# A change to a kernel

A Trainium2 kernel in raw Bass. Each change is traced through the code before it is run; then its result is given, and at the end why.

## The inputs

From the reference program:

~~~python
kernel_name = 'mk_adaln_d1_jaxref_r4_7e2388'
~~~

The reference program's inputs, by name, type and shape:

~~~text
L0_attn_query: float32 [4, 2048, 256]
L0_attn_Wq: float32 [256, 256]
L0_attn_Wk: float32 [256, 256]
L0_attn_Wv: float32 [256, 256]
L0_attn_Wo: float32 [256, 256]
L0_attn_lambda_q1: float32 [8]
L0_attn_lambda_k1: float32 [8]
L0_attn_lambda_q2: float32 [8]
L0_attn_lambda_k2: float32 [8]
L0_attn_subln_w: float32 [16]
L0_ffn_weight: float32 [256, 256]
L0_c: float32 [4, 256]
L0_wmod: float32 [256, 1536]
~~~

## The kernel

This version passes the check below. Parts that the changes do not touch are left out, as marked.

~~~python
from contextlib import ExitStack
import numpy as np
import concourse.bass as bass
from concourse import mybir
ALU = mybir.AluOpType
ACT = mybir.ActivationFunctionType
AX = mybir.AxisListType
F32 = mybir.dt.float32
BF16 = mybir.dt.bfloat16
P = 128
def wait_alone(eng, sem, value, passed):
    eng.wait_ge(sem, value)
    eng.sem_inc(passed, 1)
class Chain:
    def __init__(self, eng, sem, start, passed=None):
        self.eng, self.sem, self.start, self.count, self.passed = eng, sem, start, 0, passed
    def then(self, instruction):
        self.count += 1
        instruction.then_inc(self.sem, 1)
        self.eng.wait_ge(self.sem, self.start + self.count)
        if self.passed:
            self.eng.sem_inc(self.passed, 1)
def adaln_diff_attention(nc, x, wqT, wkT, wvT, woT, lq1, lk1, lq2, lk2, subln, wfT, cT, wmod, out):
    B, T, E = x.shape
    HD = lq1.shape[0]
    VD = 2 * HD
    NH = E // VD
    NS = 2 * NH
    NG = NS // 4
    CH = 512
    NC = T // CH
    NB = T // P
    BPC = CH // P
    EC = E // P
    PAIRS = 2
    SLOTS = 3
    PRING = 4
    LAG = 2
    VW = 32
    PARTS = 3
    UNITS = NC * NB
    BODY = 2 * UNITS
    SEGS = 2 * NC
    GP = NG // 2
    assert GP == NC
    QK_ROWS = [(0, 0), (0, 1), (1, 0), (1, 1), (0, 2), (2, 0)]
    KQ = HD * len(QK_ROWS)
    KS_ROWS = 64
    BOX = NC + 1
    HEADROOM = 20.0
    MAX_SLACK = 80.0
    MAX_SIZE = 256.0
    LAMBDA_INIT = float(0.8 - 0.6 * np.exp(-0.3 * 12))
    SCALING = float(np.float32(HD ** -0.5))
    EPS = 1e-5
    A_STEPS, E_STEPS = 8, 6
    STEP_UNITS = [NB * (n // 2) + (9, 13)[n % 2] for n in range(A_STEPS + E_STEPS)]
    M_STEPS = 8 + 1 + NC
    M_GROUPS = {3: [0, 1, 2], 4: [3, 4, 5], 5: [6, 7, 8], 6: [9, 10, 11]}
    M_UNITS = {NB * s + 10 + k: i for s, steps in M_GROUPS.items() for k, i in enumerate(steps)} | {NB * 6 + 14: 12}
    S_LINKS, E_LINKS, P_LINKS = 7, 6, 4
    M_LINKS = 2 + 4 + 8 + 1 + P_LINKS * NC
    GROUP_LOADS = 2 * 2 * len(QK_ROWS) + 2 + 1
    ROW_LOADS = 2 * 2 * len(QK_ROWS)
    EXACT_LOADS = (NG + 1) * ROW_LOADS + 1 + 2
    A_STORES = 4 + NG
    DMA = 16
    q_scr = nc.dram_tensor("q_scr", [B, PARTS, E, T], BF16, kind="Internal").ap()
    k_scr = nc.dram_tensor("k_scr", [B, PARTS, E, T], BF16, kind="Internal").ap()
    v_scr = nc.dram_tensor("v_scr", [B, NG, P, NB, 2 * VW], F32, kind="Internal").ap()
    m_scr = nc.dram_tensor("m_scr", [B, PARTS, NS, T], BF16, kind="Internal").ap()
    attn_scr = nc.dram_tensor("attn_scr", [B, E, T], F32, kind="Internal").ap()
    mod_scr = nc.dram_tensor("mod_scr", [B, 6, E], F32, kind="Internal").ap()
    with ExitStack() as ctx:
        def sb(name, shape, dt=F32):
            return ctx.enter_context(nc.sbuf_tensor(name, shape, dt))
        def sem(name):
            return ctx.enter_context(nc.semaphore(name))
# ... lines 79 to 88 left out
        gate_sign = sb("gate_sign", [B, E])
        w_sum = sb("w_sum", [P, 1])
        w_scale = sb("w_scale", [P, 1])
        w_half = sb("w_half", [P, 2])
        w_low = sb("w_low", [P, EC, E])
        lam_in = sb("lam_in", [P, 4, HD])
        lam_prod = sb("lam_prod", [P, 2, HD])
        lam_sum = sb("lam_sum", [P, 2])
        lam_exp = sb("lam_exp", [P, 2])
        coef = sb("coef", [P, 1])
        subln_sb = sb("subln_sb", [2 * 32, VD])
        keys = [sb(f"keys{i}", [P, PAIRS, T], BF16) for i in range(2)]
        queries = [sb(f"queries{i}", [P, PAIRS, T], BF16) for i in range(2)]
        values = [sb(f"values{i}", [P, NB, 2, VW]) for i in range(2)]
        probs = sb("probs", [P, PRING, PAIRS, 2, CH])
        seg_t = sb("seg_t", [P, CH // 32, 32])
        seg_r = sb("seg_r", [P, CH // 32])
        seg_rc = sb("seg_rc", [P, CH // 32])
        seg_w = sb("seg_w", [P, CH // 32, VD])
# ... lines 108 to 146 left out
        m_size = sb("m_size", [P, 4, EC])
        m_slack = sb("m_slack", [P, NB * NS])
        m_crit = sb("m_crit", [P, 3])
        m_worst = sb("m_worst", [1, 1])
        m_flag = sb("m_flag", [1, 1], mybir.dt.int32)
        m_cols = sb("m_cols", [P, NB, NS])
        m_rows = w_low[0:NS, :, :].rearrange("p c f -> p (c f)")
        m_parts = wmod_sb[0:NS, :, :].rearrange("p c f -> p (c f)").bitcast(BF16).rearrange("p (i t) -> p i t", i=PARTS)
        ps = ctx.enter_context(nc.psum_tensor("ps", [P, 8, 512], F32))
        slots = [ps[:, 2 * s:2 * s + 2, :] for s in range(SLOTS)]
        pv = ps[:, 6, :]
        aux = ps[:, 7, :]
        sp_passed, pool_passed, pe_passed, dve_passed = (sem(f"{e}_passed") for e in ("sp", "pool", "pe", "dve"))
        consts_set = sem("consts_set")
        ident_set = sem("ident_set")
        weights_loaded = sem("weights_loaded")
        small_loaded = sem("small_loaded")
        c_exp_done = sem("c_exp_done")
        start_chain = sem("start_chain")
        silu_done = sem("silu_done")
        mod_product = sem("mod_product")
# ... lines 168 to 213 left out
        m_stored = sem("m_stored")
        group_loaded = [sem(f"group_loaded{i}") for i in range(2)]
        scores_ready = sem("scores_ready")
        exp_done = sem("exp_done")
        pv_done = sem("pv_done")
        pv_read = sem("pv_read")
        s_chain = sem("s_chain")
# ... lines 221 to 227 left out
        def _(sp):
# ... lines 229 to 238 left out
            def inside(value, most, why):
                return nc.s_assert_within(value, 0, most, skip_runtime_bounds_check_because=why)
            def a_load(b, tc):
                sp.dma_start(a_x[:, :, :], x[bass.ds(b, 1), bass.ds(tc * CH, CH), :].rearrange("o (n p) e -> p (o n) e", p=P)).then_inc(a_loaded, DMA)
            def a_columns(b):
                for c in range(EC):
                    sp.dma_start(a_cols[:, :, c], mod_scr[bass.ds(b, 1), 0:2, c * P:(c + 1) * P].rearrange("o k p -> p (o k)"), allow_slow_non_contiguous=True).then_inc(a_cols_loaded, DMA)
            def a_store_qk(job, b, tc, i):
                wait_alone(sp, a_split, (job + 1) * 4 + i + 1, sp_passed)
                dst = (q_scr, k_scr)[i // 2]
                c = i % 2
                sp.dma_start(dst[bass.ds(b, 1), :, c * P:(c + 1) * P, bass.ds(tc * CH, CH)].rearrange("o s p t -> p (o s) t"),
                             a_parts[:, i, :, :]).then_inc(a_stored, DMA)
            def a_store_v(job, b, tc):
                sp.wait_ge(a_evacuated, (job + 1) * A_STEPS)
                for g in range(NG):
                    sp.dma_start(v_scr[bass.ds(b, 1), g, :, bass.ds(tc * BPC, BPC), :].rearrange("o p n w -> p (o n) w"),
                                 a_v[:, g, :, :, :].rearrange("p n h w -> p n (h w)")).then_inc(a_stored, DMA)
            def a_wait(jobs):
                wait_alone(sp, a_stored, (jobs + 1) * A_STORES * DMA, sp_passed)
            def e_loads(b, tc):
                for c in range(EC):
                    sp.dma_start(e_attn[:, c, :], attn_scr[bass.ds(b, 1), c * P:(c + 1) * P, bass.ds(tc * CH, CH)].rearrange("o p t -> p (o t)")).then_inc(e_loaded, DMA)
                sp.dma_start(e_x[:, :, :], x[bass.ds(b, 1), bass.ds(tc * CH, CH), :].rearrange("o (n p) e -> p (o n) e", p=P)).then_inc(e_loaded, DMA)
            def e_modulation(b):
                for c in range(EC):
                    sp.dma_start(e_cols[:, :, c], mod_scr[bass.ds(b, 1), 3:5, c * P:(c + 1) * P].rearrange("o k p -> p (o k)"), allow_slow_non_contiguous=True).then_inc(e_mod_loaded, DMA)
                for i, kind in enumerate((2, 5)):
                    sp.dma_start(e_gate[:, i, :], mod_scr[bass.ds(b, 1), kind, :].broadcast_to([P, E])).then_inc(e_mod_loaded, DMA)
            def e_store(job, b, tc):
                sp.wait_ge(e_evacuated, (job + 1) * E_STEPS)
                sp.dma_start(out[bass.ds(b, 1), bass.ds(tc * CH, CH), :].rearrange("o (n p) e -> p (o n) e", p=P), e_y[:, :, :]).then_inc(e_stored, DMA)
            def rows_of(b, g, buf, loaded):
                for half in range(2):
                    for r, (qp, kp) in enumerate(QK_ROWS):
                        at = 64 * half + HD * r
                        for tile, scr, part in ((queries[buf], q_scr, qp), (keys[buf], k_scr, kp)):
                            src = scr[bass.ds(b, 1), part, bass.ds(g * 4 * HD + half * 2 * HD, 2 * HD), :]
                            sp.dma_start(tile[at:at + HD, :, :], src.rearrange("o (s d) t -> d (o s) t", d=HD)).then_inc(loaded, DMA)
            def group_rows(b, g, buf):
                rows_of(b, g, buf, group_loaded[buf])
                src = v_scr[bass.ds(b, 1), bass.ds(g, 1), :, :, :]
                sp.dma_start(values[buf][:, :, :, :].rearrange("p n h w -> p n (h w)"),
                             src.rearrange("o u p n w -> p (o u n) w")).then_inc(group_loaded[buf], DMA)
            def maxima_rows(b, g, buf, loaded):
                for half in range(2):
                    at = 64 * half + KQ
                    src = m_scr[bass.ds(b, 1), :, bass.ds(g * 4 + half * 2, 2), :]
                    sp.dma_start(queries[buf][at:at + PARTS, :, :], src.rearrange("o i s t -> (o i) s t")).then_inc(loaded, DMA)
            def group_maxima(b, g, buf):
                maxima_rows(b, g, buf, group_loaded[buf])
            def m_store(b, done, value, stored):
                wait_alone(sp, done, value, sp_passed)
                sp.dma_start(m_scr[bass.ds(b, 1), :, :, :].rearrange("o i s t -> s (o i) t"), m_parts[:, :, :]).then_inc(stored, DMA)
# ... lines 293 to 308 left out
            group_maxima(0, 0, 0)
            exact_runs = sp.alloc_register("sp_exact_runs")
            sp.reg_mov(exact_runs, 0)
            with sp.Fori(0, B) as b:
                wait_alone(sp, m_flag_set, b + 1, sp_passed)
                exact = sp.value_load(m_flag[0:1, 0:1], min_val=0, max_val=1)
                with sp.If(exact > 0):
                    runs = sp.snap(exact_runs, min_val=0, max_val=B - 1)
                    wait_alone(sp, group_loaded[0], (b * GP + 1) * (GROUP_LOADS * DMA), sp_passed)
                    with sp.Fori(0, NG) as g:
                        rows_of(b, g, 0, m_rows_loaded)
                        wait_alone(sp, m_scores, (runs * NG + g + 1) * (4 * NB), sp_passed)
                    rows_of(b, 0, 0, m_rows_loaded)
                    m_store(b, exact_done, runs + 1, m_rows_loaded)
# ... lines 323 to 326 left out
                with sp.Fori(0, GP) as gp:
                    body = b * GP + gp
                    ejob = (body + (B - 1) * GP) % (B * GP)
                    after, before = (b + 1) % B, (b + B - 1) % B
                    group_rows(b, gp * 2 + 1, 1)
# ... lines 332 to 336 left out
                    for s in range(SEGS):
# ... lines 338 to 344 left out
                        if s == 6:
                            with sp.If(b < B - 1):
                                with sp.If(gp == GP - 1):
                                    m_store(after, m_done, b + 2, m_stored)
                                    sp.wait_ge(m_stored, (b + 2) * DMA)
                                    group_maxima(after, 0, 0)
                        if s == 7:
                            with sp.If(b > 0):
                                e_store(ejob, before, gp)
                            with sp.If(b < B - 1):
                                with sp.If(gp < GP - 1):
                                    a_load(after, inside(gp + 1, NC - 1, "inside If(gp < GP - 1)"))
                            with sp.If(b < B - 2):
                                with sp.If(gp == GP - 1):
                                    a_columns((b + 2) % B)
                                    a_load((b + 2) % B, 0)
                        sp.wait_ge(seg_done, body * SEGS + s + 1)
                        sp.dma_start(attn_scr[bass.ds(b, 1), bass.ds((gp * 2 + s // NC) * 32, 32), (s % NC) * CH:(s % NC + 1) * CH].rearrange("o p t -> p (o t)"),
                                     seg_o[:, :]).then_inc(seg_stored, DMA)
                        if s == NC:
                            with sp.If(gp < GP - 1):
                                sp.wait_ge(pv_done, body * BODY + UNITS)
                                g = inside(gp * 2 + 2, NG - 1, "inside If(gp < GP - 1)")
                                group_rows(b, g, 0)
                                group_maxima(b, g, 0)
                            with sp.If(b < B - 1):
                                a_wait(body + NC + 1)
                                with sp.If(gp == GP - 1):
                                    sp.wait_ge(pv_done, body * BODY + UNITS)
                                    group_rows(after, 0, 0)
                wait_alone(sp, seg_stored, (b + 1) * (GP * SEGS * DMA), sp_passed)
            e_modulation(B - 1)
            e_loads(B - 1, 0)
            with sp.Fori(0, NC) as tc:
                with sp.If(tc < NC - 1):
                    sp.wait_ge(e_evacuated, ((B - 1) * NC + tc) * E_STEPS + 2)
                    e_loads(B - 1, inside(tc + 1, NC - 1, "inside If(tc < NC - 1)"))
                e_store((B - 1) * NC + tc, B - 1, tc)
            sp.wait_ge(e_stored, (B * NC + 1) * DMA)
        @block.gpsimd
        def _(pool):
# ... lines 386 to 389 left out
            nc.gpsimd.affine_select(out=ident[:, :], in_=ident[:, :], compare_op=ALU.not_equal, fill=1.0, base=0,
                                    pattern=[[-1, P]], channel_multiplier=1).then_inc(ident_set, 1)
            for buf in range(2):
                nc.gpsimd.memset(keys[buf][:, :, :], 1.0).then_inc(consts_set, 1)
                nc.gpsimd.memset(queries[buf][:, :, :], 0.0).then_inc(consts_set, 1)
            nc.gpsimd.memset(head_mask[:, :], 1.0).then_inc(ident_set, 1)
            pool.wait_ge(ident_set, 3)
# ... lines 397 to 404 left out
            def a_power(job):
                pool.wait_ge(a_var, job + 1)
                nc.gpsimd.tensor_tensor(a_rstd[:, :], a_ve[:, :], neg_half[:, 0:BPC], ALU.pow).then_inc(a_rstd_done, 1)
            def a_split_parts(job, i):
                src = a_qk[:, i, :]
                link = Chain(pool, a_pool_chain, (job - NC) * 12 + i * 3, pool_passed)
                wait_alone(pool, a_evacuated, job * A_STEPS + 3 + i, pool_passed)
                if i == 0:
                    wait_alone(pool, a_stored, (job + 1) * A_STORES * DMA, pool_passed)
                link.then(nc.gpsimd.tensor_copy(a_parts[:, i, 0, :], src))
                link.then(nc.gpsimd.tensor_tensor(a_rest[:, :], src, a_parts[:, i, 0, :], ALU.subtract))
                link.then(nc.gpsimd.tensor_copy(a_parts[:, i, 1, :], a_rest[:, :]))
                nc.gpsimd.tensor_tensor(a_parts[:, i, 2, :], a_rest[:, :], a_parts[:, i, 1, :], ALU.subtract).then_inc(a_split, 1)
                wait_alone(pool, a_split, (job + 1) * 4 + i + 1, pool_passed)
            def a_split_with_scalar(job, i):
                src = a_qk[:, i, :]
                wait_alone(pool, a_head, job * 4 + i + 1, pool_passed)
                nc.gpsimd.tensor_tensor(a_rest[:, :], src, a_parts[:, i, 0, :], ALU.subtract).then_inc(a_rest_done, 1)
                wait_alone(pool, a_middle, job * 4 + i + 1, pool_passed)
                nc.gpsimd.tensor_tensor(a_parts[:, i, 2, :], a_rest[:, :], a_parts[:, i, 1, :], ALU.subtract).then_inc(a_split, 1)
                wait_alone(pool, a_split, (job + 1) * 4 + i + 1, pool_passed)
            def e_power(job):
                pool.wait_ge(e_var, job + 1)
                nc.gpsimd.tensor_tensor(e_rstd[:, :], e_ve[:, :], neg_half[:, 0:BPC], ALU.pow).then_inc(e_rstd_done, 1)
# ... lines 429 to 434 left out
            with pool.Fori(0, B) as b:
                with pool.Fori(0, GP) as gp:
                    body = b * GP + gp
                    ejob = (body + (B - 1) * GP) % (B * GP)
                    with pool.If(b < B - 1):
                        a_power(body + NC)
# ... lines 441 to 449 left out
                        nc.gpsimd.tensor_tensor(seg_rs[:, :], seg_ms[:, :], neg_half[0:64, :], ALU.pow).then_inc(seg_rs_done, 1)
            with pool.Fori(0, NC) as tc:
                e_power((B - 1) * NC + tc)
        @block.scalar
        def _(act):
            act.wait_ge(small_loaded, 6 * DMA)
            nc.scalar.activation(c_exp[:, :, :], c_sb[:, :, :], ACT.Exp, scale=-1.0).then_inc(c_exp_done, 1)
            act.wait_ge(lam_sum_done, 1)
            nc.scalar.activation(lam_exp[:, :], lam_sum[:, :], ACT.Exp).then_inc(lam_exp_done, 1)
            with act.Fori(0, NC) as tc:
                for i in range(4):
                    act.wait_ge(a_evacuated, tc * A_STEPS + 3 + i)
                    if i == 0:
                        act.wait_ge(a_stored, (tc + 1) * A_STORES * DMA)
                    nc.scalar.activation(a_parts[:, i, 0, :], a_qk[:, i, :], ACT.Copy).then_inc(a_head, 1)
                    act.wait_ge(a_rest_done, tc * 4 + i + 1)
                    nc.scalar.activation(a_parts[:, i, 1, :], a_rest[:, :], ACT.Copy).then_inc(a_middle, 1)
            with act.Fori(0, B * GP) as body:
                for n in range(2 * BODY):
                    u = n // PAIRS
                    act.wait_ge(scores_ready, body * (2 * BODY) + n + 1)
                    if n % PAIRS == 0 and u >= PRING:
                        act.wait_ge(pv_done, body * BODY + u - PRING + 1)
                    nc.scalar.activation(probs[:, u % PRING, n % PAIRS, :, :], slots[n % SLOTS], ACT.Exp).then_inc(exp_done, 1)
        @block.tensor
        def _(pe):
            pe.wait_ge(weights_loaded, 6 * DMA)
            pe.wait_ge(silu_done, 1)
            for k in range(3):
                for c in range(EC):
                    last = nc.tensor.matmul(ps[0:B, k, :], silu[:, c, :], wmod_sb[:, c, k * 512:(k + 1) * 512], start=(c == 0), stop=(c == EC - 1))
            last.then_inc(mod_product, 1)
            pe.wait_ge(w_sum_done, 1)
            pe.wait_ge(consts_set, 8)
            nc.tensor.matmul(ps[:, 3, 0:1], ones[:, :], w_sum[:, :], start=True, stop=True).then_inc(w_total, 1)
            pe.wait_ge(ident_set, 2)
            pe.wait_ge(setup_done, 1)
            def transposes(src, c, bank):
                for n in range(BPC):
                    last = nc.tensor.transpose(bank[:, n * P:(n + 1) * P], src[:, n, c * P:(c + 1) * P], ident[:, :])
                return last
            def token_products(hT, w, n0, bank):
                for n in range(n0, n0 + 2):
                    for c in range(EC):
                        last = nc.tensor.matmul(bank[:, (n - n0) * E:(n - n0 + 1) * E], hT[:, c, n * P:(n + 1) * P], w[:, c, :],
                                                start=(c == 0), stop=(c == EC - 1))
                return last
            def a_step(job, i, banks=(aux, aux)):
                bank = banks[i % 2]
                if i == 0:
                    pe.wait_ge(a_normed, job + 1)
                elif i <= 2 or banks[0] is banks[1]:
                    pe.wait_ge(a_evacuated, job * A_STEPS + i)
                else:
                    pe.wait_ge(a_evacuated, job * A_STEPS + i - 1)
                if i < 2:
                    last = transposes(normed, i, bank)
                elif i < 6:
                    w = (wq, wk)[(i - 2) // 2]
                    f = (i - 2) % 2
                    for c in range(EC):
                        last = nc.tensor.matmul(bank, w[:, c, f * P:(f + 1) * P], a_hT[:, c, :], start=(c == 0), stop=(c == EC - 1))
                else:
                    last = token_products(a_hT, wv, (i - 6) * 2, bank)
                last.then_inc(a_product, 1)
            def e_step(job, i, banks=(aux, aux)):
                bank = banks[i % 2]
                behind = 0 if banks[0] is banks[1] else 1
                if i == 0:
                    pe.wait_ge(e_loaded, (job + 1) * 3 * DMA)
                    pe.wait_ge(e_open, job + 1)
                elif i == 4:
                    pe.wait_ge(e_evacuated, job * E_STEPS + 4)
                elif i > behind:
                    pe.wait_ge(e_evacuated, job * E_STEPS + i - behind)
                if i < 2:
                    last = token_products(e_attn, wo, i * 2, bank)
                elif i < 4:
                    pe.wait_ge(e_normed, job + 1)
                    last = transposes(normed, i - 2, bank)
                else:
                    last = token_products(e_hT, wf, (i - 4) * 2, bank)
                last.then_inc(e_product, 1)
            def m_transposes(k):
                for n in range(BPC):
                    last = nc.tensor.transpose(aux[0:NS, n * P:(n + 1) * P], m_cols[:, k * BPC + n, :], ident[:, :])
                return last
            def m_step(m, i):
                if i == 0:
                    pe.wait_ge(m_open, m + 1)
                if i < 8:
                    for blk in (2 * i, 2 * i + 1):
                        for c in range(EC):
                            at = (blk % 2) * (NS * BOX) + c * (NS // EC) * BOX
                            for sign in range(2):
                                last = nc.tensor.matmul(aux[:, at:at + (NS // EC) * BOX], q_sign[:, c, sign, blk * P:(blk + 1) * P],
                                                        box_w[:, c, sign, :, :].rearrange("p h k -> p (h k)"), start=(sign == 0), stop=(sign == 1))
                elif i == 8:
                    pe.wait_ge(m_crit_done, m + 1)
                    last = nc.tensor.transpose(aux[0:1, 0:P], m_crit[:, 0:1], ident[:, :])
                else:
                    last = m_transposes(i - 9)
                last.then_inc(m_product, 1)
            def scores(body, u, n):
                buf, tc, blk = u // UNITS, u // NB % NC, u % NB
                if n >= SLOTS:
                    pe.wait_ge(exp_done, body * (2 * BODY) + n - SLOTS + 1)
                for half in range(2):
                    at = 64 * half
                    last = nc.tensor.matmul(slots[n % SLOTS][:, half, :], keys[buf][at:at + KS_ROWS, n % PAIRS, blk * P:(blk + 1) * P],
                                            queries[buf][at:at + KS_ROWS, n % PAIRS, tc * CH:(tc + 1) * CH], start=True, stop=True)
                last.then_inc(scores_ready, 1)
            def weighted(body, u):
                buf, blk, seg = u // UNITS, u % NB, u // NB
                if blk == 0:
                    pe.wait_ge(pv_read, body * SEGS + seg + 1)
                pe.wait_ge(exp_done, body * (2 * BODY) + PAIRS * (u + 1))
                for pair in range(PAIRS):
                    for half in range(2):
                        j = 32 * (2 * pair + half)
                        last = nc.tensor.matmul(pv[j:j + VW, :], values[buf][:, blk, half, :], probs[:, u % PRING, pair, half, :],
                                                start=(blk == 0), stop=(blk == NB - 1))
                last.then_inc(pv_done, 1)
            with pe.Fori(0, NC) as tc:
                for i in range(A_STEPS):
                    a_step(tc, i, (aux, pv))
                pe.wait_ge(a_evacuated, tc * A_STEPS + A_STEPS - 1)
            pe.wait_ge(a_evacuated, NC * A_STEPS)
            for i in range(M_STEPS):
                if i > 0:
                    pe.wait_ge(m_evacuated, i)
                m_step(0, i)
            exact_runs = pe.alloc_register("pe_exact_runs")
            pe.reg_mov(exact_runs, 0)
            with pe.Fori(0, B) as b:
                wait_alone(pe, m_flag_set, b + 1, pe_passed)
                exact = pe.value_load(m_flag[0:1, 0:1], min_val=0, max_val=1)
                with pe.If(exact > 0):
                    runs = pe.snap(exact_runs, min_val=0, max_val=B - 1)
                    wait_alone(pe, m_evacuated, (b + 1) * M_STEPS, pe_passed)
                    wait_alone(pe, pv_read, b * (GP * SEGS) + 1, pe_passed)
                    with pe.Fori(0, NG) as g:
                        pe.wait_ge(m_rows_loaded, (runs * EXACT_LOADS + (g + 1) * ROW_LOADS) * DMA)
                        for n in range(4 * NB):
                            head, blk = n // NB, n % NB
                            pair, at = head // 2, 64 * (head % 2)
                            pe.wait_ge(m_reduced, (runs * NG + g) * (4 * NB) + n + 1)
                            for k in range(NC):
                                last = nc.tensor.matmul(ps[:, 4 * (n % 2) + k, :], queries[0][at:at + KQ, pair, blk * P:(blk + 1) * P],
                                                        keys[0][at:at + KQ, pair, k * CH:(k + 1) * CH], start=True, stop=True)
                            last.then_inc(m_scores, 1)
                    wait_alone(pe, m_reduced, (runs + 1) * NG * (4 * NB) + 2, pe_passed)
                    for k in range(NC):
                        if k > 0:
                            pe.wait_ge(exact_evacuated, runs * NC + k)
                        m_transposes(k).then_inc(exact_product, 1)
                    wait_alone(pe, exact_evacuated, (runs + 1) * NC, pe_passed)
                    wait_alone(pe, m_rows_loaded, (runs + 1) * (EXACT_LOADS * DMA), pe_passed)
                    pe.reg_add(exact_runs, exact_runs, 1)
                with pe.Fori(0, GP) as gp:
                    body = b * GP + gp
                    ejob = (body + (B - 1) * GP) % (B * GP)
                    for u in range(BODY + LAG):
                        if u < BODY:
                            if u % UNITS == 0:
                                buf = u // UNITS
                                pe.wait_ge(group_loaded[buf], (body + 1) * (GROUP_LOADS * DMA))
                            for n in (PAIRS * u, PAIRS * u + 1):
                                scores(body, u, n)
                        if u >= LAG:
                            weighted(body, u - LAG)
                        if u in M_UNITS:
                            i = M_UNITS[u]
                            with pe.If(b < B - 1):
                                with pe.If(gp == GP - 1):
                                    if i > 0:
                                        pe.wait_ge(m_evacuated, (b + 1) * M_STEPS + i)
                                    if i in (0, 3):
                                        pe.wait_ge(a_evacuated, (body + NC) * A_STEPS + (7 if i == 0 else 8))
                                    if i in (3, 6, 9, 12):
                                        with pe.If(b > 0):
                                            pe.wait_ge(e_evacuated, ejob * E_STEPS + {3: 1, 6: 3, 9: 5, 12: 6}[i])
                                    m_step(b + 1, i)
                        if u in STEP_UNITS:
                            i = STEP_UNITS.index(u)
                            if i % 2 == 1 and i // 2 in M_GROUPS:
                                with pe.If(b < B - 1):
                                    with pe.If(gp == GP - 1):
                                        pe.wait_ge(m_evacuated, (b + 1) * M_STEPS + M_GROUPS[i // 2][-1] + 1)
                            if i < A_STEPS:
                                with pe.If(b < B - 1):
                                    a_step(body + NC, i)
                            elif i < A_STEPS + E_STEPS:
                                with pe.If(b > 0):
                                    e_step(ejob, i - A_STEPS)
            with pe.Fori(0, NC) as tc:
                for i in range(E_STEPS):
                    e_step((B - 1) * NC + tc, i, (aux, pv))
        @block.vector
        def _(dve):
            V = nc.vector
            link = Chain(dve, start_chain, 0)
            dve.wait_ge(c_exp_done, 1)
            link.then(V.tensor_scalar(c_exp[:, :, :], c_exp[:, :, :], 1.0, None, ALU.add))
            link.then(V.reciprocal(c_exp[:, :, :], c_exp[:, :, :]))
            V.tensor_tensor(silu[:, :, :], c_sb[:, :, :], c_exp[:, :, :], ALU.mult).then_inc(silu_done, 1)
            lam4 = lam_in[:, :, :].rearrange("p (i j) d -> p i j d", j=2)
            link.then(V.tensor_tensor(lam_prod[:, :, :], lam4[:, :, 0, :], lam4[:, :, 1, :], ALU.mult))
            V.tensor_reduce(lam_sum[:, :], lam_prod[:, :, :], axis=AX.X, op=ALU.add).then_inc(lam_sum_done, 1)
            dve.wait_ge(weights_loaded, 6 * DMA)
            V.tensor_reduce(w_sum[:, :], wf[:, :, :], axis=AX.XY, op=ALU.add, apply_absolute_value=True).then_inc(w_sum_done, 1)
# ... lines 661 to 675 left out
            V.tensor_scalar(w_half[:, 0:1], w_scale[:, :], 0.5, None, ALU.mult)
            link.then(V.tensor_scalar(w_half[:, 1:2], w_scale[:, :], -0.5, None, ALU.mult))
            V.tensor_scalar(w_low[:, :, :], wf[:, :, :], w_half[:, 1:2], w_scale[:, :], ALU.is_lt, ALU.mult)
            link.then(V.tensor_scalar(wf[:, :, :], wf[:, :, :], w_half[:, 0:1], w_scale[:, :], ALU.is_gt, ALU.mult))
            link.then(V.tensor_tensor(wf[:, :, :], wf[:, :, :], w_low[:, :, :], ALU.subtract))
            V.memset(e_open_t[:, :], 0.0).then_inc(pv_read, 1)
            link.then(V.memset(seg_r[:, :], 0.0))
            V.memset(seg_rc[:, :], 0.0).then_inc(m_reduced, 2)
            V.memset(m_worst[:, :], 0.0).then_inc(a_split, 4)
            V.memset(seg_ss[:, :], 0.0).then_inc(a_stored, A_STORES * DMA)
            V.memset(m_size[:, 0, :], 0.0).then_inc(e_stored, DMA)
            V.memset(stats[:, 0, :], 0.0).then_inc(setup_done, 1)
            dve.wait_ge(setup_done, 1)
            def norm(link, src, ve, rstd, var_sem, rstd_sem, job, done):
                for n in range(BPC):
                    last = V.bn_stats(stats[:, n, :], src[:, n, :])
                link.then(last)
                dve.sem_inc(dve_passed, 1)
                for n in range(BPC):
# ... lines 695 to 701 left out
            def a_norm(job):
                dve.wait_ge(a_loaded, (job + 1) * DMA)
                norm(Chain(dve, a_chain, job * 2), a_x, a_ve, a_rstd, a_var, a_rstd_done, job, a_normed)
            def a_bounds(job, i, tc):
                c = i % 2
                wait_alone(dve, a_evacuated, job * A_STEPS + 3 + i, dve_passed)
                src, at = a_qk[:, i, :], bass.ds(tc, 1)
                if i < 2:
                    for sign, op in enumerate((ALU.max, ALU.min)):
                        V.tensor_scalar(q_sign[:, c, sign, bass.ds(tc * CH, CH)], src, 0.0, None, op)
                    last = V.tensor_reduce(a_qabs[:, c, at], src, axis=AX.X, op=ALU.max, apply_absolute_value=True)
                else:
                    V.tensor_reduce(box[:, c, 0, at], src, axis=AX.X, op=ALU.max)
                    V.tensor_reduce(box[:, c, 1, at], src, axis=AX.X, op=ALU.min)
                    last = V.tensor_reduce(a_sum[:, c, at], src, axis=AX.X, op=ALU.add)
                last.then_inc(a_bounded, 1)
                wait_alone(dve, a_bounded, job * 4 + i + 1, dve_passed)
            def a_evacuate(job, i, m, tc, banks=(aux, aux)):
# ... lines 720 to 729 left out
                elif i < 6:
                    last = V.tensor_scalar(a_qk[:, i - 2, :], bank, SCALING if i < 4 else 1.0, None, ALU.mult)
                else:
                    for n in range(2):
                        last = V.tensor_copy(a_v[:, :, (i - 6) * 2 + n, :, 0:VD], bank[:, n * E:(n + 1) * E].rearrange("p (g h d) -> p g h d", g=NG, h=2))
# ... lines 735 to 737 left out
            def e_evacuate(job, i, m, banks=(aux, aux)):
# ... lines 739 to 749 left out
                if i in (2, 3):
                    V.tensor_scalar(e_hT[:, i - 2, :], bank, e_cols[:, 1, i - 2:i - 1], e_cols[:, 0, i - 2:i - 1], ALU.mult, ALU.add).then_inc(e_evacuated, 1)
                    return
                gate, base, dst = (0, e_x, e_x2) if i < 2 else (1, e_x2, e_y)
                link.then(V.tensor_tensor(e_tmp[:, :, :], two, e_gate[:, gate:gate + 1, :].broadcast_to([P, 2, E]), ALU.mult))
                V.tensor_tensor(dst[:, n0:n0 + 2, :], e_tmp[:, :, :], base[:, n0:n0 + 2, :], ALU.add).then_inc(e_evacuated, 1)
                wait_alone(dve, e_evacuated, job * E_STEPS + i + 1, dve_passed)
                if i == 1:
                    norm(link, e_x2, e_ve, e_rstd, e_var, e_rstd_done, job, e_normed)
            def segment(body, s):
                NQ = CH // 32
                link = Chain(dve, s_chain, (body * SEGS + s) * S_LINKS)
                if s:
                    wait_alone(dve, seg_stored, (body * SEGS + s) * DMA, dve_passed)
                else:
                    with dve.If(body > 0):
                        wait_alone(dve, seg_stored, body * (SEGS * DMA), dve_passed)
                dve.wait_ge(pv_done, body * BODY + (s + 1) * NB)
                V.transpose(seg_t[:, :, :].rearrange("p c d -> p (c d)"), pv).then_inc(pv_read, 1)
                dve.wait_ge(pv_read, body * SEGS + s + 2)
                link.then(V.reciprocal(seg_r[:, :], seg_t[:, :, VD]))
                link.then(V.tensor_scalar(seg_rc[:, :], seg_r[:, :], coef[:, 0:1], None, ALU.mult))
                link.then(V.tensor_tensor(seg_w[:, :, :], seg_t[:, :, 0:VD], seg_rc[:, :].rearrange("p (c o) -> p c o", o=1).broadcast_to([P, NQ, VD]), ALU.mult))
                link.then(V.tensor_copy(seg_w2[:, :, :], seg_w[64:128, :, :]))
                link.then(V.tensor_tensor(seg_d[:, :, :], seg_w[0:64, :, :], seg_w2[:, :, :], ALU.add))
                link.then(V.tensor_tensor(seg_sq[:, :, :], seg_d[:, :, :], seg_d[:, :, :], ALU.mult))
                link.then(V.tensor_reduce(seg_ss[0:64, :], seg_sq[:, :, :], axis=AX.X, op=ALU.add))
# ... lines 777 to 787 left out
            HH = NS // EC
            def m_prepare(m):
# ... lines 790 to 804 left out
                link.then(V.tensor_reduce(m_crit[:, 1:2], m_size[:, 0, :], axis=AX.X, op=ALU.max))
                return link
            def m_evacuate(link, m, i):
                wait_alone(dve, m_product, m * M_STEPS + i + 1, dve_passed)
# ... lines 809 to 817 left out
                elif i == 8:
                    V.tensor_reduce(m_worst[:, :], aux[0:1, 0:P], axis=AX.X, op=ALU.max).then_inc(m_evacuated, 1)
                    wait_alone(dve, m_evacuated, m * M_STEPS + 9, dve_passed)
                    V.tensor_scalar(m_flag[:, :], m_worst[:, :], MAX_SLACK, None, ALU.is_gt).then_inc(m_flag_set, 1)
                else:
                    V.tensor_scalar(m_rows, aux[0:NS, :], -1.0, HEADROOM, ALU.mult, ALU.add).then_inc(m_evacuated, 1)
                    wait_alone(dve, m_evacuated, m * M_STEPS + i + 1, dve_passed)
# ... lines 825 to 827 left out
            def maxima_parts(link, k):
                at = slice(k * CH, (k + 1) * CH)
                link.then(V.tensor_copy(m_parts[:, 0, at], m_rows))
                link.then(V.tensor_tensor(m_rows, m_rows, m_parts[:, 0, at], ALU.subtract))
                link.then(V.tensor_copy(m_parts[:, 1, at], m_rows))
                link.then(V.tensor_tensor(m_parts[:, 2, at], m_rows, m_parts[:, 1, at], ALU.subtract))
            a_norm(0)
            with dve.Fori(0, NC) as tc:
# ... lines 836 to 842 left out
            for i in range(M_STEPS):
                m_evacuate(link, 0, i)
            assert link.count == M_LINKS, link.count
            exact_runs = dve.alloc_register("dve_exact_runs")
            dve.reg_mov(exact_runs, 0)
            with dve.Fori(0, B) as b:
                wait_alone(dve, m_flag_set, b + 1, dve_passed)
                exact = dve.value_load(m_flag[0:1, 0:1], min_val=0, max_val=1)
                with dve.If(exact > 0):
                    runs = dve.snap(exact_runs, min_val=0, max_val=B - 1)
                    with dve.Fori(0, NG) as g:
                        for n in range(4 * NB):
                            head, blk = n // NB, n % NB
                            shead = 2 * (head % 2) + head // 2
                            wait_alone(dve, m_scores, (runs * NG + g) * (4 * NB) + n + 1, dve_passed)
                            V.tensor_reduce(m_cols[:, blk, bass.ds(g * 4 + shead, 1)], ps[:, 4 * (n % 2):4 * (n % 2) + 4, :], axis=AX.XY, op=ALU.max).then_inc(m_reduced, 1)
                    link = Chain(dve, exact_chain, runs * (P_LINKS * NC), dve_passed)
                    wait_alone(dve, m_stored, (b + 1) * DMA, dve_passed)
# ... lines 861 to 867 left out
                    dve.reg_add(exact_runs, exact_runs, 1)
                with dve.Fori(0, GP) as gp:
                    body = b * GP + gp
                    ejob = (body + (B - 1) * GP) % (B * GP)
                    with dve.If(b < B - 1):
                        a_norm(body + NC)
                    for s in range(SEGS):
                        if s == 3:
                            with dve.If(b < B - 1):
                                with dve.If(gp == GP - 1):
                                    link = m_prepare(b + 1)
                        for i in (2 * s, 2 * s + 1):
# ... lines 880 to 882 left out
                            elif i < A_STEPS + E_STEPS:
                                with dve.If(b > 0):
                                    e_evacuate(ejob, i - A_STEPS, b - 1)
                            if i % 2 == 0 and s in M_GROUPS:
                                with dve.If(b < B - 1):
                                    with dve.If(gp == GP - 1):
                                        if s == 6:
                                            wait_alone(dve, m_stored, (b + 1) * DMA, dve_passed)
                                        for k in M_GROUPS[s]:
                                            m_evacuate(link, b + 1, k)
                            if i == 13:
                                with dve.If(b < B - 1):
                                    with dve.If(gp == GP - 1):
                                        m_evacuate(link, b + 1, M_STEPS - 1)
                        segment(body, s)
# ... lines 898 to 900 left out
_OUTS = [((4, 2048, 256), "float32")]
def kernel(**inputs):
# ... lines 903 to 915 left out
    for name, a in laid:
        a = np.ascontiguousarray(a)
        arrays[f"in_{name}_dram"] = a
        args.append(nc.dram_tensor(f"in_{name}_dram", a.shape, mybir.dt.from_np(a.dtype), kind="ExternalInput").ap())
    for i, (shape, dtype) in enumerate(_OUTS):
        args.append(nc.dram_tensor(f"out_{i}_dram", shape, mybir.dt.from_np(np.dtype(dtype)), kind="ExternalOutput").ap())
# ... lines 922 to 925 left out
~~~

## The check

Each version is built for the chip and then run in the instruction-level simulator with its race detector on. The run must end, and the outputs must be finite and agree with the reference within bounds. A version can fail by a data race, a semaphore race, a deadlock, NaN or inf, wrong values, a read of memory that it has not written, or a refusal by the build. The simulator fills memory that was never written with NaN and refuses most reads of bytes that still belong to an earlier tile.

## Change 1, to the kernel above

~~~diff
--- before.py
+++ after.py
@@ -95,6 +95,7 @@
         lam_prod = sb("lam_prod", [P, 2, HD])
         lam_sum = sb("lam_sum", [P, 2])
         lam_exp = sb("lam_exp", [P, 2])
+        act_open = sb("act_open", [P, 2])
         coef = sb("coef", [P, 1])
         subln_sb = sb("subln_sb", [2 * 32, VD])
         keys = [sb(f"keys{i}", [P, PAIRS, T], BF16) for i in range(2)]
@@ -363,14 +364,14 @@
                                      seg_o[:, :]).then_inc(seg_stored, DMA)
                         if s == NC:
                             with sp.If(gp < GP - 1):
-                                sp.wait_ge(pv_done, body * BODY + UNITS)
+                                sp.wait_ge(pv_done, PRING + body * BODY + UNITS)
                                 g = inside(gp * 2 + 2, NG - 1, "inside If(gp < GP - 1)")
                                 group_rows(b, g, 0)
                                 group_maxima(b, g, 0)
                             with sp.If(b < B - 1):
                                 a_wait(body + NC + 1)
                                 with sp.If(gp == GP - 1):
-                                    sp.wait_ge(pv_done, body * BODY + UNITS)
+                                    sp.wait_ge(pv_done, PRING + body * BODY + UNITS)
                                     group_rows(after, 0, 0)
                 wait_alone(sp, seg_stored, (b + 1) * (GP * SEGS * DMA), sp_passed)
             e_modulation(B - 1)
@@ -456,6 +457,7 @@
             nc.scalar.activation(c_exp[:, :, :], c_sb[:, :, :], ACT.Exp, scale=-1.0).then_inc(c_exp_done, 1)
             act.wait_ge(lam_sum_done, 1)
             nc.scalar.activation(lam_exp[:, :], lam_sum[:, :], ACT.Exp).then_inc(lam_exp_done, 1)
+            nc.scalar.activation(act_open[:, :], lam_sum[:, :], ACT.Exp).then_inc(exp_done, SLOTS)
             with act.Fori(0, NC) as tc:
                 for i in range(4):
                     act.wait_ge(a_evacuated, tc * A_STEPS + 3 + i)
@@ -468,8 +470,8 @@
                 for n in range(2 * BODY):
                     u = n // PAIRS
                     act.wait_ge(scores_ready, body * (2 * BODY) + n + 1)
-                    if n % PAIRS == 0 and u >= PRING:
-                        act.wait_ge(pv_done, body * BODY + u - PRING + 1)
+                    if n % PAIRS == 0:
+                        act.wait_ge(pv_done, body * BODY + u + 1)
                     nc.scalar.activation(probs[:, u % PRING, n % PAIRS, :, :], slots[n % SLOTS], ACT.Exp).then_inc(exp_done, 1)
         @block.tensor
         def _(pe):
@@ -552,8 +554,7 @@
                 last.then_inc(m_product, 1)
             def scores(body, u, n):
                 buf, tc, blk = u // UNITS, u // NB % NC, u % NB
-                if n >= SLOTS:
-                    pe.wait_ge(exp_done, body * (2 * BODY) + n - SLOTS + 1)
+                pe.wait_ge(exp_done, body * (2 * BODY) + n + 1)
                 for half in range(2):
                     at = 64 * half
                     last = nc.tensor.matmul(slots[n % SLOTS][:, half, :], keys[buf][at:at + KS_ROWS, n % PAIRS, blk * P:(blk + 1) * P],
@@ -563,7 +564,7 @@
                 buf, blk, seg = u // UNITS, u % NB, u // NB
                 if blk == 0:
                     pe.wait_ge(pv_read, body * SEGS + seg + 1)
-                pe.wait_ge(exp_done, body * (2 * BODY) + PAIRS * (u + 1))
+                pe.wait_ge(exp_done, SLOTS + body * (2 * BODY) + PAIRS * (u + 1))
                 for pair in range(PAIRS):
                     for half in range(2):
                         j = 32 * (2 * pair + half)
@@ -581,10 +582,16 @@
                 m_step(0, i)
             exact_runs = pe.alloc_register("pe_exact_runs")
             pe.reg_mov(exact_runs, 0)
+            behind = pe.alloc_register("pe_behind")
+            pe.reg_mov(behind, 0)
             with pe.Fori(0, B) as b:
                 wait_alone(pe, m_flag_set, b + 1, pe_passed)
                 exact = pe.value_load(m_flag[0:1, 0:1], min_val=0, max_val=1)
                 with pe.If(exact > 0):
+                    with pe.If(b > 0):
+                        for u in range(BODY - LAG, BODY):
+                            weighted(b * GP - 1, u)
+                        pe.reg_mov(behind, 0)
                     runs = pe.snap(exact_runs, min_val=0, max_val=B - 1)
                     wait_alone(pe, m_evacuated, (b + 1) * M_STEPS, pe_passed)
                     wait_alone(pe, pv_read, b * (GP * SEGS) + 1, pe_passed)
@@ -609,15 +616,17 @@
                 with pe.Fori(0, GP) as gp:
                     body = b * GP + gp
                     ejob = (body + (B - 1) * GP) % (B * GP)
-                    for u in range(BODY + LAG):
-                        if u < BODY:
-                            if u % UNITS == 0:
-                                buf = u // UNITS
-                                pe.wait_ge(group_loaded[buf], (body + 1) * (GROUP_LOADS * DMA))
-                            for n in (PAIRS * u, PAIRS * u + 1):
-                                scores(body, u, n)
+                    for u in range(BODY):
+                        if u % UNITS == 0:
+                            buf = u // UNITS
+                            pe.wait_ge(group_loaded[buf], (body + 1) * (GROUP_LOADS * DMA))
+                        for n in (PAIRS * u, PAIRS * u + 1):
+                            scores(body, u, n)
                         if u >= LAG:
                             weighted(body, u - LAG)
+                        else:
+                            with pe.If(pe.snap(behind, min_val=0, max_val=1) > 0):
+                                weighted(body - 1, BODY - LAG + u)
                         if u in M_UNITS:
                             i = M_UNITS[u]
                             with pe.If(b < B - 1):
@@ -642,6 +651,9 @@
                             elif i < A_STEPS + E_STEPS:
                                 with pe.If(b > 0):
                                     e_step(ejob, i - A_STEPS)
+                    pe.reg_mov(behind, 1)
+            for u in range(BODY - LAG, BODY):
+                weighted(B * GP - 1, u)
             with pe.Fori(0, NC) as tc:
                 for i in range(E_STEPS):
                     e_step((B - 1) * NC + tc, i, (aux, pv))
@@ -682,6 +694,7 @@
             link.then(V.memset(seg_r[:, :], 0.0))
             V.memset(seg_rc[:, :], 0.0).then_inc(m_reduced, 2)
             V.memset(m_worst[:, :], 0.0).then_inc(a_split, 4)
+            V.memset(seg_t[:, :, :], 0.0).then_inc(pv_done, PRING)
             V.memset(seg_ss[:, :], 0.0).then_inc(a_stored, A_STORES * DMA)
             V.memset(m_size[:, 0, :], 0.0).then_inc(e_stored, DMA)
             V.memset(stats[:, 0, :], 0.0).then_inc(setup_done, 1)
@@ -764,7 +777,7 @@
                 else:
                     with dve.If(body > 0):
                         wait_alone(dve, seg_stored, body * (SEGS * DMA), dve_passed)
-                dve.wait_ge(pv_done, body * BODY + (s + 1) * NB)
+                dve.wait_ge(pv_done, PRING + body * BODY + (s + 1) * NB)
                 V.transpose(seg_t[:, :, :].rearrange("p c d -> p (c d)"), pv).then_inc(pv_read, 1)
                 dve.wait_ge(pv_read, body * SEGS + s + 2)
                 link.then(V.reciprocal(seg_r[:, :], seg_t[:, :, VD]))
~~~

### Trace

1. The hunks, in order.
 - New SBUF tensor `act_open` [P, 2] F32.
 - Two SP waits on `pv_done` before `group_rows(..., 0)` gain `+ PRING`.
 - ACT: a third set-up activation writes `act_open` and adds SLOTS to `exp_done`.
 - ACT: the `pv_done` wait loses `u >= PRING` and becomes `body * BODY + u + 1`.
 - PE `scores`: the `exp_done` wait loses `n >= SLOTS` and becomes `body * (2 * BODY) + n + 1`.
 - PE `weighted`: the `exp_done` wait gains SLOTS.
 - PE: register `behind`; the exact branch runs the last LAG units of the former body.
 - PE: the main loop is `range(BODY)`. The two trailing `weighted` calls move into the next body, and after the last body they run outside.
 - DVE: a memset of `seg_t` adds PRING to `pv_done`; the wait in `segment` gains PRING.

2. Sizes. T = 2048 gives NC = 4 and NB = 16. GP == NC gives GP = 4, NG = 8, NS = 32; with E = 256, VD = 16 and HD = 8. UNITS = 64, BODY = 128, so each body has 256 score steps. PRING = 4, SLOTS = 3, LAG = 2, SEGS = 8. `act_open` takes 8 bytes a partition of payload, a small growth.

3. The opening credits. Can `lam_sum` be read unwritten by `act_open`? ACT has already passed `act.wait_ge(lam_sum_done, 1)`, and DVE writes `lam_sum` under that increment. Nobody else touches `act_open`, and the function is Exp as before. For `pv_done`, the memset stands before the DVE instruction that raises `setup_done`, and PE waits `setup_done` before any `weighted`. The Trainium skill's PSUM page calls the VectorE queue strict FIFO. The first real write of `seg_t`, by `V.transpose`, needs `pv_done` above PRING, so it follows the memset's own increment.

4. The `pv_done` wait of ACT. Body 0: u = 0..3 ask 1..4, met by the credit of 4. u = 4 asks 5, which is unit 0 done, the last reader of `probs` slot 0. Body 1, u = 0 asks 129, so 125 real counts, unit 124 done; 124 % 4 = 0 is the same slot. BODY is a multiple of PRING, so the ring carries over a body boundary. u = 2 asks 131, so 127 real counts, unit 126. PE issues it in body 1 after scores of u = 0, which is before scores of u = 2. This ring closes.

5. The `exp_done` wait in `weighted`. For body 0, u = 0 it asks 3 + 2 = 5: two real exps, both pairs of unit 0. For the deferred units of body 0, called as `weighted(body - 1, 126)` in body 1, it asks 3 + 254 = 257, which is 254 real exps. For unit 127 it asks 259, which is 256. Both are the right counts, and the blocks are 14 and 15, so no `pv_read` wait is due.

6. Is a deadlock built at the boundary? SP of body 0 at s = 7 waits `seg_done`, which needs segment 7, which needs unit 127. PE issues that in body 1 at u = 1, after the wait on `group_loaded[0]` for body 1. SP issued that load at s == NC, with the maxima too inside one b; across b, `group_maxima(after, 0, 0)` comes at s = 6. Both come before SP stops at s = 7. PE's `m_flag_set` wait across b depends on step 8, done in the s = 5 block. In the exact branch the tail units come first, under `b > 0`. No cycle appears in the printed lines.

7. Do the deferred units read overwritten buffers? `values[1]` is refilled by `group_rows(b, gp * 2 + 1, 1)` at the head of the next SP body, after `sp.wait_ge(seg_done, body * SEGS + s + 1)` with s = 7, hence after segment 7 and unit 127. The PSUM bank `pv` is restarted by unit 0 of body 1, at PE u = 2, under `pv_read` >= 9; that is segment 7's transpose plus the opening one. Both hold. The SP waits with `+ PRING` ask the same 64 real counts in a body as before.

8. The `exp_done` wait in `scores`. Body 0: n = 0, 1, 2 ask 1, 2, 3, met by the credit; n = 3 asks 4, one real exp, and slot 0's reader n = 0 is done. Middle, n = 128: asks 129, so 126 real, indices 0..125; slot 128 % 3 = 2 was last read by 125. Good. Last, n = 255 in slot 0: asks 256, 253 real, indices through 252, and 252 % 3 = 0. Good.

9. Does this ring carry over a body as `probs` does? The slot is `slots[n % SLOTS]` with n local, and 256 is not a multiple of 3. At the end of body 0, n = 253 is in slot 1, 254 in slot 2, 255 in slot 0. Body 1, n = 0 uses slot 0 again, one step after n = 255. Its reader must finish, which needs 256 real exps, a count of 259. The wait asks 256 + 0 + 1 = 257, only 254 real exps, indices through 253. The exp of n = 255 is not covered, nor is 254. n = 1 in slot 1 needs 253 done and asks for 255 real counts; n = 2 in slot 2 needs 254 and asks for 256. Only n = 0 is short.

10. Does another wait order it? In the old code the drain `weighted(body, 127)` waited for all 256 exps before the next body; that wait went with `range(BODY + LAG)`. Now PE's last acts in body 0 are scores 254, 255 and `weighted(0, 125)`, which waits 252 real exps. The largest STEP_UNITS entry is 109 and the largest M_UNITS entry is 110, so nothing later. At body 1, u = 0 the only other wait is `group_loaded[0]` >= 2 bodies' worth, whose source was SP after unit 63 of body 0; it says nothing of exp 255. The deferred units, which do wait for all exps, are issued after scores n = 0 and 1.

11. So in body 1 the two matmuls of n = 0 write PSUM banks 0 and 1 while the Exp activation of n = 255 still reads, or has yet to read, those banks. `scores_ready` orders only the earlier write before that read. The Trainium skill says a TensorE write and a ScalarE read of one bank and quadrant at once raise a collision, and that engines are ordered only by semaphores. The same hole recurs at every boundary inside one b, and at a change of b unless the exact branch runs.

12. Forecast. Lines left out in `segment`, `a_step` and `m_prepare` do not touch this PE-to-ACT order. The slot overlap at body 1, n = 0 is fixed by the counts and needs no rare schedule: exps 254 and 255 are still due when the wait opens. Wrong probabilities would follow, but the race detector meets the unordered write and read first. A data race on the score banks is expected.

Verdict before the run: it fails with a data race (chance of passing: 4 in 100).

### Result

The version failed with a data race.

~~~text
PsumBankConflict: PSUM bank conflict (core 0): PE WRITE(ps) and the earlier Activation READ(ps) both use PSUM bank 0, partitions 0-31, and nothing orders them: the earlier instruction is Activation instruction #291 and engine PE is only synchronized with Activation instructions through #289.
Prior Instruction I-2873 : ACT Activation wait:S[scores_ready]>=R[Activation_tmp_2870] out=[dt.float32@probs_set+7168:[[8192, 128], [1, 1024]]] in=[dt.float32@ps_set:[[4096, 128], [1, 1024]], 0, 1, 0] func=ActivationFunctionType.Exp  update:S[exp_done]++1
Current Instruction I-3643 :  PE Matmult wait:S[exp_done]>=R[PE_tmp_3640] out=[dt.float32@ps_set:[[4096, 128], [1, 512]]] in=[dt.bfloat16@queries0_set:[[4096, 64], [1, 512]], dt.bfloat16@keys0_set:[[4096, 64], [1, 128]]] start_tensor_calc=True stop_tensor_calc=True tile_size=(64, 128) tile_position=(0, 0) 
~~~

## Trying a fix

Step 9 found it: I-2873 is exp 255 (`probs_set+7168`, ring slot 3, pair 1), Activation #291; I-3643 is body 1's n = 0 score, covered only through #289, exp 253. The first wait of `scores` must cover all 256 former exps, count 259. The `probs` ring needs no change.

~~~diff
--- before.py
+++ after.py
@@ -555,5 +555,5 @@
             def scores(body, u, n):
                 buf, tc, blk = u // UNITS, u // NB % NC, u % NB
-                pe.wait_ge(exp_done, body * (2 * BODY) + n + 1)
+                pe.wait_ge(exp_done, body * (2 * BODY) + max(n + 1, SLOTS))
                 for half in range(2):
                     at = 64 * half
~~~

At n = 0 the wait now asks 256 * body + 3, so all former exps are done; in body 0 the credit meets it. Exp 254 needs only unit 123, already issued before the boundary, and exp 255 follows it, so no cycle arises. The deferred units stay in the next body. The remaining risk is an order hidden in left-out lines that relied on the old drain; the printed waits suggest none. Chance of passing: 89 in 100.

The patched version passed the check.

The run confirms that the patched line closes the race and that no deadlock arises in the simulator; the patched version was not run on a chip. The patch cures the fault: the wait covers exp 255, the last reader of slot 0. Unit 126 stays behind scores 0 and 1, and unit 127 behind scores 0 to 3. It gives up score 0's overlap with exps 254 and 255 of the former body. Score 1 and unit 126 come later in PE's queue, so they lose their overlap with exp 255 too. The printed lines show no other place to mend.

## Why change 1 failed

The rule comes from the PSUM page of the Trainium skill and from the check: PE writes and ScalarE reads of one bank and quadrant need a semaphore between them. Before change 1, the trailing `weighted` of unit 127 waited for all 256 exps before the next body, which protected the local slot index at the boundary. The change moves that call behind scores 0 to 3 of the next body. A chip could raise `PSUM_COLLISION` or overwrite unread scores (not run).

The trace in hindsight. The forecast was right. Steps 9 and 10 decided it, with the count that falls short and the removed drain. Two details of the trace are false, and neither bears on the verdict. Step 10 says that the deferred units "do wait for all exps", but by step 5's own counts unit 126 waits for 254; only unit 127 waits for all 256, and it is issued after scores 0 to 3. Step 12 speaks of lines left out in `a_step`, which is printed whole. The result settles the race at n = 0; that "Wrong probabilities would follow" in step 12 is not run. The patched version's pass shows that no deadlock stood at the moved boundary in the simulator, as step 6 argued.

To carry over. When a drain between loop bodies is removed, recount each ring across the boundary: if a body's step count is not a multiple of the ring's slots, an index local to the body breaks the wait's distance. Here `probs` carried over (128 % 4 = 0), but the score slots did not (256 % 3 = 1).
